# A change to a kernel

A Trainium2 kernel in Tile. Each change is traced through the code before it is run; then its result is given, and at the end why.

## The inputs

From the reference program:

~~~python
kernel_name = 'mk_conv_preact_d2_conv_nchw384_d61436'
def setup_inputs(seed: int = 0):
    np.random.seed(seed)
    _w = jnp.asarray
    def _rec_inputs():
        import jax
        import jax.numpy as jnp
        _gk = jax.random.key(seed)
        x = -0.0003483 + 1 * jax.random.normal(jax.random.fold_in(_gk, 1), (1, 384, 192, 192), jnp.float32)
        return x
    x = _rec_inputs()
    def _L0_conv_setup():
        import jax, jax.numpy as jnp
        import numpy as np
        from jax import lax
        DIM = 384
        HEADS = 8
        DS = 2
        def _topk_softmax(attn, kk):
            idx = lax.top_k(attn, kk)[1]
            mask = jax.nn.one_hot(idx, attn.shape[-1], dtype=attn.dtype).sum(-2)
            return jax.nn.softmax(jnp.where(mask > 0, attn, -jnp.inf), axis=-1)
        key = jax.random.key(seed)
        ks = jax.random.split(key, 6)
        d = DIM
        x = jax.random.normal(ks[0], (1, d, 192, 192), jnp.float32)
        w_qkv = jax.random.normal(ks[1], (3 * d, d), jnp.float32) * 0.02
        b_qkv = jnp.zeros((3 * d,), jnp.float32)
        w_dw = jax.random.normal(ks[2], (3 * d, 1, 3, 3), jnp.float32) * 0.1
        b_dw = jnp.zeros((3 * d,), jnp.float32)
        w_proj = jax.random.normal(ks[3], (d, d), jnp.float32) * 0.02
        b_proj = jnp.zeros((d,), jnp.float32)
        temperature = jnp.ones((HEADS, 1, 1), jnp.float32)
        a1 = jnp.array([0.2], jnp.float32)
        a2 = jnp.array([0.2], jnp.float32)
        a3 = jnp.array([0.2], jnp.float32)
        a4 = jnp.array([0.2], jnp.float32)
        return {'x': x, 'w_qkv': w_qkv, 'b_qkv': b_qkv, 'w_dw': w_dw, 'b_dw': b_dw, 'w_proj': w_proj, 'b_proj': b_proj, 'temperature': temperature, 'a1': a1, 'a2': a2, 'a3': a3, 'a4': a4}
    _L0_conv_all = _L0_conv_setup()
    _L0_conv_in = {k: v for k, v in _L0_conv_all.items() if k in ('w_qkv', 'b_qkv', 'w_dw', 'b_dw', 'w_proj', 'b_proj', 'temperature', 'a1', 'a2', 'a3', 'a4', )}
    del _L0_conv_all
    def _L1_conv_setup():
        import jax, jax.numpy as jnp
        import numpy as np
        STRIDE = 1
        PAD = 3
        def _dwconv(x, w, stride, pad):
            C = x.shape[1]
            return jax.lax.conv_general_dilated(x, w, window_strides=(stride, stride), padding=[(pad, pad), (pad, pad)], dimension_numbers=('NCHW', 'OIHW', 'NCHW'), feature_group_count=C)
        key = jax.random.key(seed)
        k1, k2 = jax.random.split(key)
        x = jax.random.normal(k1, (16, 384, 64, 64), dtype=jnp.float32)
        k_sz = 7
        fan_out = 1 * k_sz * k_sz
        std = np.sqrt(2.0 / fan_out).astype(np.float32)
        weight = jax.random.normal(k2, (384, 1, k_sz, k_sz), dtype=jnp.float32) * std
        return {'x': x, 'weight': weight}
    _L1_conv_all = _L1_conv_setup()
    _L1_conv_in = {k: v for k, v in _L1_conv_all.items() if k in ('weight', )}
    del _L1_conv_all
    return {
        "x": x,
        "L0_conv_w_qkv": _L0_conv_in["w_qkv"],
        "L0_conv_b_qkv": _L0_conv_in["b_qkv"],
        "L0_conv_w_dw": _L0_conv_in["w_dw"],
        "L0_conv_b_dw": _L0_conv_in["b_dw"],
        "L0_conv_w_proj": _L0_conv_in["w_proj"],
        "L0_conv_b_proj": _L0_conv_in["b_proj"],
        "L0_conv_temperature": _L0_conv_in["temperature"],
        "L0_conv_a1": _L0_conv_in["a1"],
        "L0_conv_a2": _L0_conv_in["a2"],
        "L0_conv_a3": _L0_conv_in["a3"],
        "L0_conv_a4": _L0_conv_in["a4"],
        "L1_conv_weight": _L1_conv_in["weight"],
    }
~~~

## The kernel

This version passes the check below. Parts that the changes do not touch are left out, as marked.

~~~python
from contextlib import ExitStack
import concourse.bass as bass
import concourse.tile as tile
from concourse import mybir
from concourse.masks import make_identity
from concourse._compat import with_exitstack
F32 = mybir.dt.float32
AF = mybir.ActivationFunctionType
ALU = mybir.AluOpType
AX = mybir.AxisListType
P = 128
C = 384
KT = C // P
O3 = 3 * C
CT = O3 // P
HW = 192
PS = HW // 2
# ... lines 18 to 22 left out
PR = 4
NB = PS // PR
IR = 2 * PR
BLK = IR * HW
PB = PR * PS
SUB = BLK // 512
NX = 3
GN_EPS = 1e-5
PAIR = 2 * HC
TURN = PAIR
# ... lines 33 to 41 left out
    for ct in range(KT)
# ... lines 43 to 51 left out
NT = HW // TR
# ... lines 53 to 61 left out
ONE = TOP + HALO * NQ
# ... lines 63 to 90 left out
):
# ... lines 92 to 94 left out
    const = ctx.enter_context(tc.tile_pool(name="const", bufs=1))
# ... lines 96 to 110 left out
    for kt in range(KT):
# ... lines 112 to 127 left out
    wq = const.tile([P, KT, O3], F32, name="wq")
# ... lines 129 to 158 left out
        ps = pool.tile([P, KT, n], F32, name=name)
# ... lines 160 to 172 left out
        for kt in range(KT):
# ... lines 174 to 190 left out
        ps = pool.tile([P, C], F32, name=f"af_{name}", tag=tag or f"af_{name}")
# ... lines 192 to 200 left out
    rowp = bctx.enter_context(tc.tile_pool(name="rowp", bufs=1))
    ROW = (NT + 2) * (PS + 2)
# ... lines 203 to 209 left out
    vrows, rowbuf = row_tiles(rowp, "rows", 3)
    xctx = ExitStack()
    xpool = xctx.enter_context(tc.tile_pool(name="xpool", bufs=NX))
    parkp = xctx.enter_context(tc.tile_pool(name="parkp", bufs=1))
    def load_x(b, name):
        xb = xpool.tile([P, KT, BLK], F32, name=f"{name}{b}", tag="xb")
# ... lines 216 to 236 left out
    held = {b: xpool.tile([P, KT, BLK], F32, name=f"xs{b}", tag="xb") for b in range(NX)}
# ... lines 238 to 241 left out
    more = parkp.tile([P, len(begun_qk) - 4 - len(spots), 512], F32, name="more")
# ... lines 243 to 245 left out
    rstd0 = const.tile([P, KT], F32, name="rstd0")
# ... lines 247 to 249 left out
    keep = tc.keep_in_program_order
    with tc.tile_pool(name="stp", bufs=1) as stp, tc.tile_pool(name="xsp", bufs=5) as xsp:
# ... lines 252 to 261 left out
        of = stp.tile([P, P], F32, name="of")
# ... lines 263 to 267 left out
        whole = stp.tile([P, P], F32, name="whole")
# ... lines 269 to 300 left out
        def normed(kt, ps, mid):
# ... lines 302 to 305 left out
            last = nc.vector.scalar_tensor_tensor(
                rstd, g[:, 1:2], GN_EPS, rstd, ALU.add, ALU.subtract
# ... lines 308 to 314 left out
        rest0 = (NB - NX) / NB
        most = [None] * KT
        for b in reversed(range(NB)):
            if b == NX - 1:
                most[:TWO] = [aggregate(kt, NX, NB, "most") for kt in range(TWO)]
# ... lines 320 to 333 left out
            if b < NX:
                xb = held[b][:, 0:TWO]
# ... lines 336 to 340 left out
            if b == NB - 1:
# ... lines 342 to 350 left out
        for kt in range(TWO):
            normed(kt, total(f"gs0_{kt}", 2, terms[kt]), mids[:, kt : kt + 1])
        for kt in range(TWO):
# ... lines 354 to 356 left out
        for lo, hi in ((0, 2 * C), (2 * C, O3)):
            for kt in range(TWO):
                nc.scalar.mul(wq[:, kt, lo:hi], wq[:, kt, lo:hi], rstd0[:, kt : kt + 1])
        def begin(i):
            b, ct, g = begun_qk[i]
            ps = next(large)
            rows = held[b].rearrange("p t (r c) -> p t r c", c=HW)
            for kt in range(TWO):
                keep(
                    nc.tensor.matmul(
                        ps, wq[:, kt, ct * P : (ct + 1) * P], rows[:, kt, :, g * 64 : (g + 1) * 64],
                        start=(kt == 0), stop=(kt == TWO - 1), skip_group_check=True,
# ... lines 369 to 377 left out
        kt = TWO
        mid = mids[:, kt : kt + 1]
        for b in [*range(NB - 2, NX, -2), NX, *reversed(range(NX))]:
            n = 2 if b > NX else 1
            if b == NX - 1:
                most = aggregate(kt, NX, NB, "most")
                ps = total(
                    "gs_mid0_2", 1,
                    [(sel(1, 2), means[1]), (shared[:, P:], me), (whole, most[:, 0:1])],
# ... lines 387 to 392 left out
            if b < NX:
                xb = held[b][:, kt]
# ... lines 395 to 400 left out
        ps = total("gs0_2", 2, [(sel(1, 2), ds[1]), (shared[:, P:], de), (whole, d)])
        stats0, settled = normed(kt, ps, mid)
        nc.vector.tensor_tensor(chmean[:, kt : kt + 1], d[:, 0:1], mid, ALU.add)
        bias_ps = next(small)
        def leave(ct, kt):
            keep(
                nc.tensor.matmul(
                    bias_ps[:, ct : ct + 1], wq[:, kt, ct * P : (ct + 1) * P],
                    mean0[:, kt : kt + 1], start=False, stop=(ct == CT - 1 and kt == KT - 1),
                    skip_group_check=True,
                )
            )
        keep(
            nc.tensor.matmul(
                bias_ps[:, 0:CT], ident, none, start=True, stop=False, skip_group_check=True
            )
        )
        for ct in range(2 * KT):
            for kt in range(TWO):
                leave(ct, kt)
    for i in range(3):
        w = wq[:, TWO, i * C : (i + 1) * C]
        nc.scalar.mul(w, w, rstd0[:, TWO : TWO + 1])
    with tc.issue_after(loaded):
        whole = (C - TURN) // P
        nc.sync.dma_start(
            wp[:, 0:whole], wprojT[TURN : TURN + whole * P].rearrange("(t p) o -> p t o", p=P)
        )
        over = C - TURN - whole * P
        nc.sync.dma_start(wp[0:over, whole], wprojT[C - over :])
        nc.sync.dma_start(wp[over:P, whole], wprojT[0:TURN])
# ... lines 432 to 436 left out
    def fill(dst, ct, *shape):
# ... lines 438 to 443 left out
        nc.scalar.mul(dst, src, negb[:, ct : ct + 1])
    def row_borders(tiles):
        for ct, t in enumerate(tiles):
            fill(t[:, :, 0 : PS + 2 : PS + 1], 2 * KT + ct, NT + 2, 2)
            fill(t[:, 0, :], 2 * KT + ct, PS + 2)
            fill(t[:, NT + 1, :], 2 * KT + ct, PS + 2)
# ... lines 450 to 453 left out
    def image_rows(ct, b, t0, nt):
        return bass.AP(
            x.tensor,
            x.offset + (ct * P * HW + t0 * TR + b * RB) * HW,
            [[HW * HW, P], [TR * HW, nt], [1, RB * HW]],
        )
    def convolve(i, t0, ct, xb, pin):
        b, rows = order[i], place(i)
        o = (2 * KT + ct) * P
        ps = pv.tile([P, UT, 512], F32, name=f"pv{b}_{t0}_{ct}", tag="pv")
        for u in range(UT):
            for kt in range(KT):
                pin(
                    nc.tensor.matmul(
                        ps[:, u, 0 : RB * HW], wq[:, kt, o : o + P], xb[:, u, kt, :],
# ... lines 469 to 471 left out
        pin(
            nc.vector.tensor_reduce(
                rows[ct][:, 1 + t0 : 1 + t0 + UT, 1 : PS + 1],
                ps[:, :, 0 : RB * HW].rearrange("p u (a w b) -> p u w a b", a=2, b=2),
# ... lines 476 to 479 left out
    with ExitStack() as bx:
        padp = bx.enter_context(tc.tile_pool(name="padp", bufs=1))
        qkp = bx.enter_context(tc.tile_pool(name="qkp", bufs=5))
        trp = bx.enter_context(tc.tile_pool(name="trp", bufs=1))
        gwp = bx.enter_context(tc.tile_pool(name="gwp", bufs=1))
        def weights(kt, i0, i1):
            g = gwp.tile([P, GR, GQ, TR], F32, name=f"g{kt}_{i0}", tag="g")
# ... lines 487 to 498 left out
            yield
# ... lines 500 to 527 left out
        with tc.issue_after(loaded):
            for kt in range(KT):
                cs = slice(kt * P, (kt + 1) * P)
                for f in (ONE, BOT + HALO * NQ):
# ... lines 532 to 535 left out
                    for k in range(2):
                        one = f + k == ONE
                        nc.sync.dma_start(
                            sh[f + k - TOP, cs], z[:, 0:RUN] if one else z[:, RUN : 2 * RUN]
                        )
        rings = [
            padp.tile([P, 2, 3 * PR + 2, PS + 2], F32, name=f"ring{pair}") for pair in range(KT)
# ... lines 543 to 545 left out
        def pinned(ins):
            keep(ins)
            while ins.ins.engine == mybir.EngineType.PE and between and next(between[0], between) is between:
                between.pop(0)
            return ins
        def pooled(b, ct, xb, taps):
            rows = xb.rearrange("p t (r c) -> p t r c", c=HW)
            t = ring[ct]
            r0 = 1 + b % 3 * PR
            for g in range(3):
                begun, there = sums_qk.pop((b, ct, g), (None, False))
                ps = begun
                if not there:
                    ps = next(large)
                    if begun is not None:
                        nc.scalar.copy(ps, begun)
                for kt in range(KT) if begun is None else (TWO,):
                    ins = nc.tensor.matmul(
                        ps,
                        wq[:, kt, ct * P : (ct + 1) * P],
# ... lines 566 to 568 left out
                        skip_group_check=begun is not None,
# ... lines 570 to 580 left out
                some(taps, 2)
        def biases():
# ... lines 583 to 585 left out
            nc.vector.tensor_tensor(negb, bias_ps[:, 0:CT], bq, ALU.subtract)
            nc.vector.tensor_tensor(bdb, sumd, negb, ALU.mult)
            nc.vector.tensor_tensor(bdb, bd, bdb, ALU.subtract)
            for ct in range(2 * KT):
                fill(ring[ct][:, :, 0 : PS + 2 : PS + 1], ct, 3 * PR + 2, 2)
                fill(ring[ct][:, 0, :], ct, PS + 2)
        def bordered(b, ct):
            t = ring[ct]
            row = slice(1, PS + 1)
            if b % 3 == 0 and b > 0:
                nc.scalar.copy(t[:, 3 * PR + 1, row], t[:, 1, row])
            if b == NB - 1:
                fill(t[:, 3 * PR + 1, :], ct, PS + 2)
            elif b % 3 == 2:
                nc.scalar.copy(t[:, 0, row], t[:, 3 * PR, row])
        def depthwise(b, ct, dst, pin):
            r0 = b % 3 * PR
            acc = sum_bank(b)[:, 0:C].rearrange("p (r c) -> p r c", c=PS)
            for tap in range(9):
                i, j = divmod(tap, 3)
                src = ring[ct][:, r0 + i : r0 + i + PR, j : j + PS]
                w = wd[:, ct, tap : tap + 1]
                if tap == 0:
                    pin(
                        nc.vector.tensor_scalar(
                            acc, src, w, bdb[:, ct : ct + 1], ALU.mult, ALU.add
                        )
                    )
                else:
                    into = dst if tap == 8 else acc
                    pin(nc.vector.scalar_tensor_tensor(into, src, w, acc, ALU.mult, ALU.add))
                yield
        def some(taps, n):
            for _ in range(n):
                next(taps, None)
# ... lines 621 to 623 left out
        def turned(side, turns):
            for a in range(P // Q):
                for f in range(P // Q):
                    nc.sync.dma_start(
                        side[f * Q : (f + 1) * Q].rearrange("p c (t n) -> p (c t) n", n=P)[
# ... lines 629 to 634 left out
                    yield
        def products(b, sides):
            nonlocal multiplied
            for j in range(PB // P):
                for lo in range(0, C, PAIR):
                    multiplied = keep(
                        nc.tensor.matmul(
# ... lines 642 to 645 left out
                            stop=(b == NB - 1 and j == PB // P - 1),
                            skip_group_check=True,
                        )
                    ).ins
                    yield
        nc.tensor.matmul(
            grams, z[:, RUN : RUN + P], z[:, RUN : RUN + grams.shape[1]], start=True, stop=False,
            skip_group_check=True,
        )
        multiplied = sum_pool = None
        turning = {}
        sides = {}
        def sum_bank(b):
            if sum_pool is not None:
                return sum_pool.tile([P, C], F32, name=f"acc{b}", tag="tr")
# ... lines 661 to 666 stand in the diff
                if next(waiting[0], waiting) is waiting:
                    waiting.pop(0)
                else:
                    n -= 1
        def squared(b, ct, flat):
# ... lines 672 to 680 stand in the diff
            s, t = divmod(ct, KT)
            if (b, s) not in turning:
                turning[b, s] = [
                    trp.tile(
                        [P, PB // P, KT, P], F32, name=f"turns{b}_{s}", tag=f"turns{s}"
                    ), 0
                ]
            flat = dst.rearrange("p h w -> p (h w)")
            ins = nc.vector.transpose(
                turning[b, s][0][:, :, t], flat.rearrange("p (c n) -> p c n", n=P)
# ... lines 691 to 697 stand in the diff
                    pass
        MOVED = (0, 4)
        turn_of_part = 0
        begun_dw, ready = {}, []
        def unit(b, ct, tap):
            nonlocal turn_of_part
            if tap == 0:
                begun_dw[b, ct] = qkp.tile([P, PR, PS], F32, name=f"qk{b}_{ct}", tag="qk")
            dst = begun_dw[b, ct]
            flat = dst.rearrange("p h w -> p (h w)")
            r0 = b % 3 * PR
            i, j = divmod(tap, 3)
            src = ring[ct][:, r0 + i : r0 + i + PR, j : j + PS]
            w = wd[:, ct, tap : tap + 1]
            if tap == 0:
                keep(
                    nc.scalar.activation(
                        dst, src, AF.Identity, bias=bdb[:, ct : ct + 1], scale=w
                    )
                )
            else:
                part = parts[turn_of_part % len(parts)]
                turn_of_part += 1
                keep(nc.scalar.mul(part.rearrange("p (h w) -> p h w", w=PS), src, w))
# ... lines 722 to 735 stand in the diff
                    dst = begun_dw.pop((b, ct))
# ... lines 737 to 743 stand in the diff
                        into = dst if tap == 8 else acc
                        keep(
                            nc.vector.scalar_tensor_tensor(
                                into, src, w, before, ALU.mult, ALU.add
                            )
                        )
                        before = acc
                        if tap == 8:
                            transposed(b, ct, dst)
                        yield
        def finish(b, ct, dst, taps):
            some(taps, 9)
            transposed(b, ct, dst)
            fill_in(99)
        rn = const.tile([P, 2 * KT], F32, name="rn")
        rkb = const.tile([P, C], F32, name="rkb")
        def norms():
            nc.vector.tensor_reduce(rn, ssq, AX.X, ALU.add)
            nc.gpsimd.tensor_tensor(rn, rn, halfpos, ALU.pow)
            nc.vector.tensor_scalar_max(rn, rn, 1e-12)
            nc.vector.reciprocal(rn, rn)
            tps = ptr.tile([P, C], F32, name="tps", tag="tr")
            for t in range(KT):
                keep(
                    nc.tensor.matmul(
                        tps[:, t : t + 1], hsel[:, t * P : (t + 1) * P], tmpr, start=True,
                        stop=True,
                    )
                )
            nc.vector.tensor_tensor(rn[:, 0:KT], rn[:, 0:KT], tps[:, 0:KT], ALU.mult)
# ... lines 774 to 779 stand in the diff
            for ct in range(2 * KT):
                dst, taps = None, iter(())
                if b > 0:
                    dst = qkp.tile([P, PR, PS], F32, name=f"qk{b}_{ct}", tag="qk")
                    taps = depthwise(b - 1, ct, dst, lambda ins: ins)
                if b == 0 and ct < 2:
                    if ct == 0:
                        pooled(b, 0, xb, taps)
                        pooled(b, 1, xb, taps)
                        biases()
                else:
                    pooled(b, ct, xb, taps)
                bordered(b, ct)
                if last is not None:
                    finish(*last)
# ... lines 795 to 874 stand in the diff
            product(bank_of(n), wq_of(0, 2 * pair), block_of(xbs[b], 0, 0, half), True)
            keep(nc.scalar.copy((bank_b0, bank_b1)[n % 2][:, 0:HN], bank_of(n)[:, 0:HN]))
        def second(n):
# ... lines 878 to 893 stand in the diff
        def joined(k, bank, with_, op):
            keep(nc.vector.tensor_tensor(added[:, k], bank[:, 0:HN], with_, op))
# ... lines 896 to 902 stand in the diff
                loose = weights_of(b - 1)
# ... lines 904 to 928 stand in the diff
                base(n + 1)
            joined(1, into_c, shared5[n % 2], ALU.add)
            joined(1, bank_of(n), added[:, 1], ALU.max)
            joined(0, into_b, shared5[n % 2], ALU.add)
# ... lines 933 to 952 stand in the diff
            r0 = 1 + b % 3 * PR
            wide = added.rearrange("p k (h w e) -> p k h w e", w=PS // 2, e=2)
            keep(
                nc.vector.tensor_tensor(
                    rings[pair][:, :, r0 : r0 + PR, 1 + half * (PS // 2) : 1 + (half + 1) * (PS // 2)],
                    wide[:, :, :, :, 0], wide[:, :, :, :, 1], ALU.max,
# ... lines 959 to 973 stand in the diff
        ptr = psx.enter_context(tc.tile_pool(name="ptr", bufs=3, space=PSUM))
        sum_pool = ptr
        xvb = []
        for n in range(3):
            t = xpool.tile([P, 2, UT, KT, RB * HW], F32, name=f"xv_begun{n}", tag="xb")
            for k in range(2):
                i, t0 = divmod((2 * n + k) * UT, NT)
                for kt in range(KT):
                    nc.sync.dma_start(t[:, k, :, kt], image_rows(kt, order[i], t0, UT))
                xvb += [(i, t0, ct, t[:, k]) for ct in range(KT)]
        between.append(products(NB - 3, sides.pop(NB - 3)))
        for k in range(12):
            for _ in range(min(4, len(later))):
                unit(*later.pop(0))
            convolve(*xvb.pop(0), pinned)
            some(taps, 4)
            while ready:
                transposed(*ready.pop(0))
            fill_in(99)
            if len(sides.get(NB - 2, ())) == 2:
                between.append(products(NB - 2, sides.pop(NB - 2)))
        for _ in taps:
            pass
        while ready:
            transposed(*ready.pop(0))
        fill_in(99)
        for _ in range(2):
            convolve(*xvb.pop(0), pinned)
        norms()
        for _ in products(NB - 1, sides.pop(NB - 1)):
            pass
        for args in xvb:
            convolve(*args, pe_keep)
        for tiles in vrows:
            row_borders(tiles)
    xctx.close()
    def attention(ap):
# ... lines 1011 to 1018 left out
        nc.vector.tensor_tensor(scaled[0:PAIR], grams[0:PAIR], rkb[0:PAIR], ALU.mult)
# ... lines 1020 to 1024 left out
        scores = nc.vector.tensor_tensor(
            att, att, rn[:, 0:KT].unsqueeze(2).to_broadcast([P, KT, HC]), ALU.mult
        )
        yield
        rank = ap.tile([P, KT, HC], F32, name="rank")
        after = ap.tile([P, HH], F32, name="after")
# ... lines 1031 to 1034 left out
        before, behind = [ap.tile([P, KT, HC], F32, name=n) for n in ("before", "behind")]
        for mt in range(KT):
# ... lines 1037 to 1044 left out
            yield
# ... lines 1046 to 1049 left out
            yield
# ... lines 1051 to 1057 left out
            yield
            nc.vector.tensor_tensor(
                tri, tri, lower.unsqueeze(1).to_broadcast(full), ALU.mult
            )
            yield
            for t, order in ((before, "p s d e -> p s d e"), (behind, "p s d e -> p s e d")):
# ... lines 1064 to 1067 left out
                yield
        nc.vector.tensor_tensor(rank, before, behind, ALU.subtract)
# ... lines 1070 to 1074 left out
        nc.vector.scalar_tensor_tensor(
            rank[:, :, 0:HH], rank[:, :, 0:HH], float(HH), firsts, ALU.add, ALU.subtract
        )
        yield
# ... lines 1079 to 1082 left out
        nc.vector.tensor_tensor(ex, att, top.unsqueeze(2).to_broadcast(row3), ALU.subtract)
        nc.scalar.activation(ex, ex, AF.Exp)
        yield
        mix = ap.tile(row3, F32, name="mix")
        for i, kk in enumerate(KKS):
            em = ap.tile(row3, F32, name=f"em{i}", tag="em")
            nc.vector.scalar_tensor_tensor(em, rank, float(kk), ex, ALU.is_lt, ALU.mult)
            rs = ap.tile([P, KT], F32, name=f"rs{i}", tag="rs")
            nc.vector.tensor_reduce(rs, em, AX.X, ALU.add)
            nc.vector.reciprocal(rs, rs)
            nc.vector.tensor_scalar_mul(rs, rs, aw[:, i : i + 1])
            rsb = rs.unsqueeze(2).to_broadcast(row3)
            if i == 0:
                nc.vector.tensor_tensor(mix, em, rsb, ALU.mult)
            else:
                nc.vector.tensor_tensor(em, em, rsb, ALU.mult)
                nc.vector.tensor_tensor(mix, mix, em, ALU.add)
            yield
# ... lines 1101 to 1105 left out
        yield "last"
# ... lines 1107 to 1120 left out
    rowp2 = dx.enter_context(tc.tile_pool(name="rowp2", bufs=1))
    vp = dx.enter_context(tc.tile_pool(name="vp", bufs=6))
    xp2 = dx.enter_context(tc.tile_pool(name="xp2", bufs=3))
    xvp = dx.enter_context(tc.tile_pool(name="xvp", bufs=1))
    xvs = xvp.tile([P, NT, KT, RB * HW], F32, name="xv")
    H = PBC // 2
    vrows += row_tiles(rowp2, "rows2", 2)[0]
    for tiles in vrows[3:]:
        row_borders(tiles)
    def load_v(i, t0):
        xb = xvs[:, t0 : t0 + UT]
        for kt in range(KT):
# ... lines 1133 to 1135 left out
    def depthwise_v(i, ct, dys, pin=lambda ins: ins):
        b = order[i % NBC]
        if (i, ct) not in vbs:
            tag = f"vlast{i}" if i >= NBC - 1 else "vb"
            vbs[i, ct] = vp.tile(
                [P, NT, PS], F32, name=f"vb{i}_{ct}", tag=tag, bufs=KT if i >= NBC - 1 else 2 * KT
            )
        dst = vbs[i, ct]
        for dy in dys:
# ... lines 1145 to 1147 left out
            for j in range(3):
                src = rows[:, t0 : t0 + NT, j : j + PS]
                w = wd[:, 2 * KT + ct, 3 * dy + j : 3 * dy + j + 1]
                if (i, ct) in begun:
                    pin(nc.vector.scalar_tensor_tensor(dst, src, w, dst, ALU.mult, ALU.add))
                else:
                    begun.add((i, ct))
                    pin(
                        nc.vector.tensor_scalar(
                            dst, src, w, bdb[:, 2 * KT + ct : 2 * KT + ct + 1], ALU.mult, ALU.add
# ... lines 1158 to 1160 left out
    with tc.tile_pool(name="ap", bufs=1) as ap:
        chain, seen = attention(ap), []
        def advance(n):
            for _ in range(n):
                if "last" not in seen:
                    seen.append(next(chain))
# ... lines 1167 to 1174 left out
        for ct in range(KT):
            depthwise_v(1, ct, (0, 1))
        advance(99)
        xb = load_v(AHEAD, 0)
        for ct in range(KT):
            depthwise_v(AHEAD - 2, ct, (2,), keep)
            convolve(AHEAD, 0, ct, xb, keep)
        for _ in chain:
            pass
    bpm = const.tile([P, KT], F32, name="bpm")
    with tc.issue_after(settled):
        nc.vector.tensor_tensor(bpm, bp, mean0, ALU.subtract)
# ... lines 1187 to 1190 left out
    gp = dx.enter_context(tc.tile_pool(name="gp", bufs=1))
    yp = dx.enter_context(tc.tile_pool(name="yp", bufs=3))
    sxp = dx.enter_context(tc.tile_pool(name="sxp", bufs=1))
    sxs = []
    for i in range(3):
        t = sxp.tile([P, LEAD + CP * RB * RUN + LEAD], F32, name=f"sx{i}")
        nc.gpsimd.memset(t, 0.0)
        sxs.append(t)
    junk = wq[:, 0:2, 0 : RB * NT * NJ].rearrange("p k (n j) -> p k n j", j=NJ)
    def attend(i, pin=lambda ins: ins):
        b = order[i % NBC]
        vb = [vbs.pop((i, ct)).rearrange("p t c -> p (t c)") for ct in range(KT)]
        gl = gp.tile([P, KT, PBC], F32, name=f"gl{b}", tag="gl")
        for h in range(2):
            for ct in range(KT):
                dts = MEET[ct]
                ps = ptr.tile([P, C], F32, name=f"po{b}_{ct}_{h}", tag="tr")
# ... lines 1208 to 1221 left out
    def project(i, ot, gl, pin=lambda ins: ins):
        b = order[i % NBC]
        y = yp.tile([P, NT, NJ, 2], F32, name=f"y{b}_{ot}", tag="y")
        yh = y.rearrange("p (h t) j e -> p h (t j e)", h=2)
        for h in range(2):
            ps = ptr.tile([P, C], F32, name=f"pr{b}_{ot}_{h}", tag="tr")
# ... lines 1228 to 1243 left out
    def load_r(i, ot):
        if i == NBC - 1:
            return xvs[:, :, ot]
        xr = xp2.tile([P, NT, RB * HW], F32, name=f"xr{order[i % NBC]}_{ot}", tag="xr")
        nc.sync.dma_start(xr, image_rows(ot, order[i % NBC], 0, NT))
        return xr
    def residual(i, ot, y, xr, pin):
        b = order[i % NBC]
        flat = sxs[(i * KT + ot) % len(sxs)]
# ... lines 1253 to 1255 left out
        for e, f in ((1, 2), (0, 3)):
            for a in range(RB):
                pin(
                    nc.vector.tensor_tensor(
                        bass.AP(
                            flat.tensor, flat.offset + at(e) + a * RUN,
                            [flat.ap[0], [JP, NT], [1, NJ], [at(f) - at(e), 2]],
# ... lines 1263 to 1268 left out
            yield
# ... lines 1270 to 1275 left out
        for k, (e, f) in enumerate(((1, 2), (3, 0))):
            pin(
                nc.scalar.activation(
                    junk,
                    bass.AP(
                        flat.tensor, flat.offset + at(e),
                        [flat.ap[0], [at(f) - at(e), 2], [JP, RB * NT], [1, NJ]],
# ... lines 1283 to 1286 left out
            if k == 0:
                yield
        cs = slice(ot * P, (ot + 1) * P)
        def rows_of(a, nv, shift):
            o = LEAD + a * RUN + shift
            return bass.AP(
                flat.tensor, flat.offset + o, [flat.ap[0], [RB * RUN, nv], [1, RUN]]
            )
        for a in range(RB):
# ... lines 1296 to 1298 left out
            if r >= TR - HALO:
                halos.append(((r - TR + HALO) * NQ, -JP))
            if r < HALO:
                halos.append((BOT - TOP + r * NQ, JP))
# ... lines 1303 to 1314 left out
        for ct in range(KT if i > AHEAD else 0):
# ... lines 1316 to 1320 left out
        xb = load_v(i, UT)
        for ct in range(KT):
# ... lines 1323 to 1330 left out
        xb = load_v(i, 2 * UT)
# ... lines 1332 to 1338 left out
        for _ in sums[2]:
# ... lines 1340 to 1342 left out
        for ct in range(KT):
            depthwise_v(j, ct, dys[1:] if (j, ct) == (NBC - 1, 0) else dys, keep)
    before = [()] * KT
    for j in range(NBC - 2, NBC + 1):
        gl = attend(j, keep)
        after = []
# ... lines 1349 to 1358 left out
        before = after
    for ot in range(KT):
        for _ in before[ot]:
# ... lines 1362 to 1364 left out
    with ExitStack() as ex_:
        fixed = ex_.enter_context(tc.tile_pool(name="fixed", bufs=1))
        wbufs = [fixed.tile([P, CB, 2 * P], F32, name=f"w_{i}") for i in range(3)]
        early = ex_.enter_context(tc.tile_pool(name="early", bufs=1))
# ... lines 1369 to 1448 left out
        with tc.tile_pool(name="gps1", bufs=1, space=PSUM) as gps:
# ... lines 1450 to 1510 left out
        for kt in range(1, KT):
# ... lines 1512 to 1579 left out
        later = {2 * kt: kt for kt in range(1, KT)}
        for n in range(steps):
# ... lines 1582 to 1591 left out
            def sums(q, steps):
                if q not in ahead:
                    ahead[q] = pc.tile([P, 2, 512], F32, name=f"pc{n}_{q}", tag="pc")
                for k in range(2):
                    i = 2 * q + k
                    for j in steps:
                        lhs, rhs = (
# ... lines 1599 to 1690 left out
~~~

## The check

Each version is built for the chip and then run in the instruction-level simulator with its race detector on. The run must end, and the outputs must be finite and agree with the reference within bounds. A version can fail by a data race, a semaphore race, a deadlock, NaN or inf, wrong values, a read of memory that it has not written, or a refusal by the build. The simulator fills memory that was never written with NaN and refuses most reads of bytes that still belong to an earlier tile. Tile gives a tile its slot at its first write; tiles of one tag take their slots in the order in which the code first writes them, while other ready work may be reordered; a deadlock over slots is found when the kernel is built. The race detector takes semaphore waits and drains, with what follows from them, as order. Queue order serves between TensorE's matmuls and transposes, except in the row-tile case below; on another engine it does not order a compute instruction's write after an earlier compute instruction's read, whatever the distance. It also counts as data races, when nothing orders them, two engines on one PSUM bank and 32-partition quadrant, reads included; two matmuls from different row tiles of one tiling mode into one bank and quadrant; and two Pool instructions in which different Q7 cores both read or both write the same 16 partitions, the cores being counted from each operand's start partition. A wait on an engine's compute instruction covers its earlier compute instructions. Most reads of SBUF or PSUM bytes last written under another tensor's name are refused, padding included.

## Change 1, to the kernel above

~~~diff
--- before.py
+++ after.py
@@ -661,6 +661,7 @@
             return next(small) if b == 0 else bank_r
         def pe_keep(ins):
             return keep(ins) if ins.ins.engine == mybir.EngineType.PE else ins
+        odd_side = rowbuf[:, 3 * KT * ROW - PB // P * C :].rearrange("p (c n) -> p c n", n=C)
         waiting = []
         def fill_in(n):
             while n > 0 and waiting:
@@ -672,9 +673,12 @@
             squares(b, ct, flat)
             yield
         def sided(b, s, turns):
-            side = trp.tile(
-                [P, PB // P, C], F32, name=f"qkT{b}_{s}", tag=f"qkT{s}", bufs=2 - s
-            )
+            if s == 1 and b % 2 == 1:
+                side = odd_side
+            else:
+                side = trp.tile(
+                    [P, PB // P, C], F32, name=f"qkT{b}_{s}", tag=f"qkT{s}", bufs=2 - s
+                )
             sides.setdefault(b, []).append(side)
             yield from turned(side, turns)
         def transposed(b, ct, dst):
@@ -691,7 +695,7 @@
             )
             if b > 0:
                 keep(ins)
-            waiting.insert(0, squared(b, ct, flat))
+            waiting.append(squared(b, ct, flat))
             turning[b, s][1] += 1
             if turning[b, s][1] == KT:
                 for _ in sided(b, s, turning.pop((b, s))[0]):
@@ -722,14 +726,18 @@
                 keep(nc.gpsimd.tensor_tensor(flat, flat, part, ALU.add))
             if tap == 8:
                 ready.append((b, ct, dst))
-        def moved(b, s):
-            whole = [(b - 1, 0, 3 * (s - 3)), (b - 2, 4, 3 * s)][s < 3]
-            first = {2: 1, 4: 2, 5: 3, 1: 5}.get(s)
-            out = [(*whole[:2], whole[2] + k) for k in range(3)]
-            if first is not None:
-                out += [(b - 1 - (s < 2), first, k) for k in range(AHEAD_TAPS)]
-            return [u for u in out if u[0] > 0]
-        AHEAD_TAPS = 2
+        AHEAD_TAPS = (9, 2, 2, 3, 9, 3)
+        UNITS = [
+            [(0, 3), (3, 2), (5, 0), (5, 1)],
+            [(0, 4), (0, 5), (5, 2), (4, 0), (4, 1)],
+            [(0, 6), (0, 7), (0, 8), (4, 2), (4, 3), (4, 4)],
+            [(4, 5), (4, 6), (4, 7), (4, 8)],
+            [(1, 0), (1, 1), (0, 0), (0, 1)],
+            [(0, 2), (2, 0), (2, 1), (3, 0), (3, 1)],
+        ]
+        def units_of(b, s):
+            b -= 1 + (s < 4)
+            return [(b, ct, tap) for ct, tap in UNITS[s]] if b > 0 else []
         def summed_up():
             for b in range(1, NB):
                 for ct in (1, 2, 3, 5):
@@ -737,7 +745,7 @@
                     r0 = b % 3 * PR
                     acc = sum_bank(b)[:, 0:C].rearrange("p (r c) -> p r c", c=PS)
                     before = dst
-                    for tap in range(AHEAD_TAPS, 9):
+                    for tap in range(AHEAD_TAPS[ct], 9):
                         i, j = divmod(tap, 3)
                         src = ring[ct][:, r0 + i : r0 + i + PR, j : j + PS]
                         w = wd[:, ct, tap : tap + 1]
@@ -774,6 +782,71 @@
             along_free(rkb, rn[:, KT : 2 * KT], ptr, "rk", "tr", keep)
         def weights_of(b):
             return weights(*pieces[b]) if b < len(pieces) else iter(())
+        flat = more.rearrange("p k n -> p (k n)")
+        HN = PB
+        parts = [flat[:, k * HN : (k + 1) * HN] for k in range(4)]
+        parts += [rowbuf[:, (12 + k) * HN : (13 + k) * HN] for k in range(3)]
+        combos = flat[:, 4 * HN : 4 * HN + KT * 5 * P].rearrange(
+            "p (o k n) -> p o k n", k=5, n=P
+        )
+        mixes = [
+            rowbuf[:, k * 4 * HN : (k + 1) * 4 * HN].rearrange("p (k n) -> p k n", n=HN)
+            for k in range(2)
+        ]
+        shared5 = [rowbuf[:, (8 + k) * HN : (9 + k) * HN] for k in range(2)]
+        added = rowbuf[:, 10 * HN : 12 * HN].rearrange("p (k n) -> p k n", n=HN)
+        ratio = const.tile([P, 2], F32, name="ratio")
+        def wq_of(kt, ct):
+            return wq[:, kt, ct * P : (ct + 1) * P]
+        def combined():
+            keep(nc.vector.reciprocal(ratio, rstd0[:, 0:2]))
+            keep(nc.vector.tensor_tensor(ratio[:, 0:1], ratio[:, 0:1], rstd0[:, 1:2], ALU.mult))
+            keep(nc.vector.tensor_tensor(ratio[:, 1:2], ratio[:, 1:2], rstd0[:, 0:1], ALU.mult))
+            for pair in range(KT):
+                one, two = 2 * pair, 2 * pair + 1
+                s1, s2, s3, s4, a22 = [combos[:, pair, k] for k in range(5)]
+                tt = nc.gpsimd.tensor_tensor
+                keep(nc.gpsimd.tensor_scalar_mul(a22, wq_of(1, two), ratio[:, 1:2]))
+                keep(tt(s1, wq_of(0, two), a22, ALU.add))
+                keep(tt(s2, s1, wq_of(0, one), ALU.subtract))
+                keep(tt(s3, wq_of(0, one), wq_of(0, two), ALU.subtract))
+                keep(nc.gpsimd.tensor_scalar_mul(s4, s2, ratio[:, 0:1]))
+                keep(tt(s4, wq_of(1, one), s4, ALU.subtract))
+                keep(nc.gpsimd.tensor_scalar_mul(a22, a22, -1.0))
+        groups = [(b, pair, half) for b in range(2, NB) for half in range(2) for pair in range(KT)]
+        xbs = {2: held[2]}
+        def block_of(xb, kt, s, half):
+            return xb[:, kt].rearrange("p (h s w) -> p s h w", s=2, w=HW)[
+                :, s, :, half * PS : (half + 1) * PS
+            ]
+        def prescaled(b, half):
+            keep(
+                nc.scalar.mul(
+                    mixes[half][:, 0:2].rearrange("p k (h w) -> p k h w", w=PS),
+                    xbs[b][:, 1].rearrange("p (h s w) -> p s h w", s=2, w=HW)[
+                        :, :, :, half * PS : (half + 1) * PS
+                    ],
+                    ratio[:, 0:1],
+                )
+            )
+        def mixed(b, half):
+            t4, t2, t1, t3 = [
+                mixes[half][:, k].rearrange("p (h w) -> p h w", w=PS)
+                for k in range(4)
+            ]
+            b11, b12 = [block_of(xbs[b], 0, s, half) for s in range(2)]
+            tt = nc.gpsimd.tensor_tensor
+            keep(tt(t1, b12, b11, ALU.subtract))
+            keep(tt(t3, t2, b12, ALU.subtract))
+            yield
+            keep(tt(t2, t3, b11, ALU.add))
+            keep(tt(t4, t2, t4, ALU.subtract))
+        def product(ps, lhs, rhs, start=False):
+            keep(
+                nc.tensor.matmul(
+                    ps[:, 0:HN], lhs, rhs, start=start, stop=True, skip_group_check=True
+                )
+            )
         last = None
         for b in range(2):
             xb = held.pop(b)
@@ -795,80 +868,22 @@
                     last = None
                 if b > 0:
                     last = b - 1, ct, dst, taps
+                if b == 1 and ct == 2:
+                    combined()
+                    prescaled(2, 0)
+                    for _ in mixed(2, 0):
+                        pass
             if b == 0:
                 with tc.issue_after(stats0):
                     for _ in weights_of(b):
                         pass
         finish(*last)
-        flat = more.rearrange("p k n -> p (k n)")
-        HN = PB
-        parts = [flat[:, k * HN : (k + 1) * HN] for k in range(4)]
-        parts += [rowbuf[:, (16 + k) * HN : (17 + k) * HN] for k in range(2)]
-        combos = flat[:, 4 * HN : 4 * HN + KT * 5 * P].rearrange(
-            "p (o k n) -> p o k n", k=5, n=P
-        )
-        mixes = [
-            rowbuf[:, k * 4 * HN : (k + 1) * 4 * HN].rearrange("p (k n) -> p k n", n=HN)
-            for k in range(3)
-        ]
-        shared5 = [rowbuf[:, (12 + k) * HN : (13 + k) * HN] for k in range(2)]
-        added = rowbuf[:, 14 * HN : 16 * HN].rearrange("p (k n) -> p k n", n=HN)
-        ratio = const.tile([P, 2], F32, name="ratio")
-        keep(nc.vector.reciprocal(ratio, rstd0[:, 0:2]))
-        keep(nc.vector.tensor_tensor(ratio[:, 0:1], ratio[:, 0:1], rstd0[:, 1:2], ALU.mult))
-        keep(nc.vector.tensor_tensor(ratio[:, 1:2], ratio[:, 1:2], rstd0[:, 0:1], ALU.mult))
-        def wq_of(kt, ct):
-            return wq[:, kt, ct * P : (ct + 1) * P]
-        for pair in range(KT):
-            one, two = 2 * pair, 2 * pair + 1
-            s1, s2, s3, s4, a22 = [combos[:, pair, k] for k in range(5)]
-            tt = nc.gpsimd.tensor_tensor
-            keep(nc.gpsimd.tensor_scalar_mul(a22, wq_of(1, two), ratio[:, 1:2]))
-            keep(tt(s1, wq_of(0, two), a22, ALU.add))
-            keep(tt(s2, s1, wq_of(0, one), ALU.subtract))
-            keep(tt(s3, wq_of(0, one), wq_of(0, two), ALU.subtract))
-            keep(nc.gpsimd.tensor_scalar_mul(s4, s2, ratio[:, 0:1]))
-            keep(tt(s4, wq_of(1, one), s4, ALU.subtract))
-            keep(nc.gpsimd.tensor_scalar_mul(a22, a22, -1.0))
-        groups = [(b, pair, half) for b in range(2, NB) for pair in range(KT) for half in range(2)]
-        xbs = {2: held.pop(2)}
-        def block_of(xb, kt, s, half):
-            return xb[:, kt].rearrange("p (h s w) -> p s h w", s=2, w=HW)[
-                :, s, :, half * PS : (half + 1) * PS
-            ]
-        def prescaled(b, half):
-            keep(
-                nc.scalar.mul(
-                    mixes[(2 * b + half) % 3][:, 0:2].rearrange("p k (h w) -> p k h w", w=PS),
-                    xbs[b][:, 1].rearrange("p (h s w) -> p s h w", s=2, w=HW)[
-                        :, :, :, half * PS : (half + 1) * PS
-                    ],
-                    ratio[:, 0:1],
-                )
-            )
-        def mixed(b, half):
-            t4, t2, t1, t3 = [
-                mixes[(2 * b + half) % 3][:, k].rearrange("p (h w) -> p h w", w=PS)
-                for k in range(4)
-            ]
-            b11, b12 = [block_of(xbs[b], 0, s, half) for s in range(2)]
-            tt = nc.gpsimd.tensor_tensor
-            keep(tt(t1, b12, b11, ALU.subtract))
-            keep(tt(t3, t2, b12, ALU.subtract))
-            yield
-            keep(tt(t2, t3, b11, ALU.add))
-            keep(tt(t4, t2, t4, ALU.subtract))
-        def product(ps, lhs, rhs, start=False):
-            keep(
-                nc.tensor.matmul(
-                    ps[:, 0:HN], lhs, rhs, start=start, stop=True, skip_group_check=True
-                )
-            )
+        held.clear()
         def bank_of(n):
             return (bank_x, bank_y)[n % 2]
         def share(n):
             b, pair, half = groups[n]
-            product(bank_of(n), combos[:, pair, 0], mixes[(2 * b + half) % 3][:, 2], True)
+            product(bank_of(n), combos[:, pair, 0], mixes[half][:, 2], True)
             keep(nc.scalar.copy(shared5[n % 2], bank_of(n)[:, 0:HN]))
         def base(n):
             b, pair, half = groups[n]
@@ -878,16 +893,10 @@
             b, pair, half = groups[n]
             product(bank_of(n), wq_of(1, 2 * pair), block_of(xbs[b], 1, 0, half))
         taps = summed_up()
-        rate = (5, 4, 5, 5, 4, 5)
+        rate = (4, 5, 4, 4, 5, 4)
         grammed = iter(())
         loose = iter(())
         mixing = iter(())
-        prescaled(2, 0)
-        for _ in mixed(2, 0):
-            pass
-        prescaled(2, 1)
-        mixing = mixed(2, 1)
-        next(mixing)
         share(0)
         base(0)
         second(0)
@@ -896,7 +905,7 @@
         for n, (b, pair, half) in enumerate(groups):
             s = n % 6
             more_to_come = n + 1 < len(groups)
-            units = moved(b, s) if b > 2 or s > 1 else []
+            units = units_of(b, s)
             if s == 0:
                 if b + 1 < NB:
                     xbs[b + 1] = load_x(b + 1, "xq")
@@ -904,25 +913,39 @@
                 if b > 2:
                     grammed = products(b - 3, sides.pop(b - 3))
             one, two = 2 * pair, 2 * pair + 1
-            t4, t2, t1, t3 = [mixes[(2 * b + half) % 3][:, k] for k in range(4)]
+            t4, t2, t1, t3 = [mixes[half][:, k] for k in range(4)]
             s1, s2, s3, s4, a22 = [combos[:, pair, k] for k in range(5)]
             into_b, into_c, into_d = (bank_b0, bank_b1)[n % 2], bank_c, bank_d
-            number = rate[s] if b > 2 or s > 3 else (2 if b == 2 and s == 3 else 0)
+            number = rate[s] if b > 2 or s == 5 else 0
+            scaling = s == 0 or (s == 3 and b + 1 < NB)
             product(into_b, s2, t2)
             keep(nc.scalar.copy(into_c[:, 0:HN], into_b[:, 0:HN]))
-            some(grammed, 4)
+            some(grammed, 1)
             product(bank_of(n), wq_of(2, one), block_of(xbs[b], 2, 0, half))
+            some(grammed, 1)
             product(into_b, s3, t3)
+            early = int(s != 4)
+            for u in units[0:early]:
+                unit(*u)
             keep(nc.scalar.copy(into_d[:, 0:HN], into_b[:, 0:HN]))
             if more_to_come:
                 share(n + 1)
-            if s % 2 == 0 and (b > 2 or s > 0):
-                bb, p = (b, s // 2 - 1) if s else (b - 1, KT - 1)
+            if scaling:
+                mixing = (b, 1) if s == 0 else (b + 1, 0)
+                prescaled(*mixing)
+                mixing = mixed(*mixing)
+            if s in (1, 4):
+                for _ in mixing:
+                    pass
+            if s in (4, 5) or (s == 0 and b > 2):
+                bb, p = (b, s - 4) if s else (b - 1, KT - 1)
                 bordered(bb, 2 * p)
                 bordered(bb, 2 * p + 1)
             product(into_c, s4, block_of(xbs[b], 1, 1, half))
             product(into_c, wq_of(2, one), block_of(xbs[b], 2, 1, half))
-            for u in units[0:2]:
+            fill_in(1 + (s > 3))
+            first = early if scaling else early + 1 + (s < 4)
+            for u in units[early:first]:
                 unit(*u)
             product(into_b, wq_of(2, two), block_of(xbs[b], 2, 1, half))
             if more_to_come:
@@ -933,20 +956,12 @@
             some(taps, min(1, number))
             product(into_d, a22, t4)
             product(into_d, wq_of(2, two), block_of(xbs[b], 2, 0, half))
-            fill_in(2)
-            if b + 1 < NB and s in (3, 5):
-                prescaled(b + 1, int(s == 5))
-            for u in units[2:]:
+            if scaling:
+                next(mixing)
+            for u in units[first:]:
                 unit(*u)
-            if s == 0:
-                for _ in mixing:
-                    pass
-            elif s in (1, 2):
+            if s in (2, 5):
                 next(loose, None)
-            elif b + 1 < NB:
-                if s in (3, 5):
-                    mixing = mixed(b + 1, int(s == 5))
-                next(mixing, None)
             if more_to_come:
                 second(n + 1)
             joined(0, into_d, added[:, 0], ALU.max)
@@ -959,15 +974,15 @@
                 )
             )
             some(taps, max(0, number - 1))
-            if s in (0, 3):
-                while ready:
-                    transposed(*ready.pop(0))
+            if ready and s in (3, 4):
+                transposed(*ready.pop(0))
         xbs.clear()
-        bordered(NB - 1, 2 * KT - 2)
-        bordered(NB - 1, 2 * KT - 1)
-        later = [u for s in range(3) for u in moved(NB, s)]
+        for ct in (4, 5):
+            bordered(NB - 1, ct)
+        later = [u for s in range(3) for u in units_of(NB, s)]
+        later += [(NB - 1, 1, k) for k in range(AHEAD_TAPS[1])] + units_of(NB, 3)
         for ct in (2, 0, 3, 5, 4):
-            later += [(NB - 1, ct, k) for k in range(9 if ct in MOVED else AHEAD_TAPS)]
+            later += [(NB - 1, ct, k) for k in range(AHEAD_TAPS[ct])]
         some(taps, 3)
         qx.close()
         pv = psx.enter_context(tc.tile_pool(name="pv", bufs=2, space=PSUM))
~~~

### Trace

1. The diff, in order.
 - `odd_side`: the last `PB // P * C` = 1152 columns of rowbuf, viewed [P,3,384].
 - `sided`: odd blocks with s=1 use `odd_side`; the others keep tag qkT{s}.
 - `waiting.append` replaces `insert(0, ...)`.
 - `moved` gives way to `UNITS`/`units_of`; `AHEAD_TAPS` becomes per-ct; `summed_up` starts at `AHEAD_TAPS[ct]`.
 - `parts`, `combos`, `mixes`, `shared5`, `added` and `ratio` move ahead of the b<2 loop; mixes drop from 3 to 2, parts grow from 6 to 7. `combined()`, `prescaled(2,0)` and `mixed(2,0)` run at b==1, ct==2.
 - `groups` runs half outside pair; `rate`, `grammed`, `mixing`, `bordered`, `fill_in` and `transposed` are retimed.
 - The tail's `later` list is rebuilt.

2. Does the new rowbuf map overlap? HN = PB = 384. mixes take 0..3072, shared5 3072..3840, added 3840..4608, parts[4:7] 4608..5760. The xv_begun tile likely fills the same KT*BLK = 4608 words as the other tiles of its tag: 2*UT*3*384 then gives UT=2. load_v at 0, UT and 2*UT gives NT=6. ROW = 8*98 = 784, so 3*KT*ROW = 7056 and odd_side is 5904..7056. They are disjoint. row_tiles is left out; its size as exactly 3*KT*ROW is taken from the slice. In `more`, 4*384 + 1920 = 3456 words, as before.

3. Can the tail's convolve results be hit by rowbuf scratch? xvb covers i=0 and 1. With set-major rows, sets 0 and 1 end at 4704; the last interior word of set 1 is 3920+6*98+96 = 4604, below parts[4] at 4608. Row 7, from 4606, is a border, filled by `row_borders` after all units and after `products(NB-1)`. place(i) is left out; nothing printed puts i=0 or 1 in set 2.

4. Does early `combined()` overwrite parked sums still to be read? combos lie in `more`, which holds sums for begun_qk. That list's body is left out. `pooled(1, 0, ...)` and `pooled(1, 1, ...)` run in the trips before and pop the last of them. The printed lines show no later reader.

5. Mixes by half. s=0..2 use mixes[0], s=3..5 mixes[1]. At s=0, `prescaled(b, 1)` writes mixes[1], last read at s=5 of b-1; mixed finishes at s=1; `share(n + 1)` first reads it at s=2. At s=3, mixes[0] is refilled for b+1 (x loaded at s=0), last read at s=2, finished at s=4, first read by share at s=5. For b=23, s=3 is not scaling, and the s=4 loop over an exhausted generator does nothing. b=2, half 0 is built in step 4's place.

6. Units against taps. Block B has units at s=4,5 of group B+1 and s=0..3 of group B+2; `b > 0` drops the rest. Taps per block: 7+7+6+6 = 26; the rates 4+5+4+4+5+4 sum to 26. Starting at b=2, s=5, cumulative counts are 4, 8, 13, 17, 21, 26. ct1 starts at s=5 (units at s=4), ct2 at s=0 (units s=5), ct3 at s=2 (last unit s=0), ct5 at s=3 (last unit s=1). ct0 and ct4 get all nine taps from units, finishing at s=2 and s=3, and are transposed at s=3 and s=4.

7. Ring hazards. Block B+2 overwrites B-1, whose last row feeds B's taps 0..2. Pair p is written at the end of s=p. Pair 0: ct0's tap 2 and ct1's tap 2 are at s=5 of group B+1. Pair 1: (3,2) and ct2's tap 2, the eighth tap, are at s=0. Pair 2: (5,2) at s=1; is (4,2) at s=2 too late? early=1, first=3, so (4,2) goes out in `units[first:]`, ahead of the last join and the ring write of that trip. Closed by that position, with Tile tracking the WAR.
 B+1 is complete for pair p at s=3+p; `bordered` runs at s=4, s=5 and next s=0, ahead of those taps 6..8. Row 0's rewrite for B+2 comes at s>=4, after B's top taps.

8. Slots of tag qk, bufs=5: could a first write sit ahead of the squares that free its slot? First-write order is 1,0,2,3,5,4. squared yields once. Queue entries: ct1 at s=0, ct2 at s=2, ct3 and ct0 at s=3, ct5 and ct4 at s=4. `fill_in(1 + (s > 3))` issues ct1 at s=1, ct2 at s=3, ct3 and ct0 at s=4, ct5 and ct4 at s=5, each before that trip's later units. (4,0) at s=1 comes in units[3:], after ct1's squares. The next (1,0) at s=4 needs ct0, already issued; next ct3 at s=5 needs ct5, also issued. At most five are live. FIFO append is what makes this hold.

9. Sides. products has 3*(384/96) = 12 yields (8 heads of 48, PAIR=96); two per trip over six trips gives exactly 12 by s=5. sided(B,1) is at group B+2, s=4, while products(B-1) is still running there, hence the second buffer. odd_side is rewritten for B+2 at group B+4, s=4, after products(B) ended in group B+3; program order is right and Tile makes the DMA wait for the matmuls. qkT1 serves even blocks the same way. s=0 is appended before s=1, so operand order holds.

10. Tail. 47 units fit 12*4. `some(taps, 3)` ends ct1 of 22 exactly at tap 7, before `qx.close()`. Then four taps per k: ct3 of 22 starts at k=1, ct5 at k=3; block 23's ct1 starts at k=4 with (23,1,1) issued in that trip; ct2 at k=6, ct3 at k=8 with (3,2) just issued, ct5 at k=9 with (5,2) just issued. The 52nd tap falls in k=11. Slots: k=1's (4,0) needs ct1, squared by k=0's fill_in(99); 23's ct5 at k=8 needs 22's ct4, freed at k=5; 23's ct4 at k=9 needs 23's ct1, freed at k=6. sides[22] is full at k=5; sides[23] fills at k=8 and k=11, after products(21) drained in the first convolves.

11. Engines: unit uses ACT and Pool on SBUF only, combined/mixed Pool on SBUF, PSUM copies stay on ACT. The operand kinds are those in use before. xb slots: block b+1 reuses b-2, whose reads ended.

12. Forecast: nothing traced fails. The riskiest new access is `combined()` writing `more` at b==1, closed by the parked sums being popped before it; next is (4,2) at s=2, closed by its place before the ring write. Left-out begun_qk, place and row_tiles leave some doubt.

Verdict before the run: it passes the check (chance of passing: 82 in 100).

### Result

The version passed the check.

## Why change 1 passed

A near version deadlocked:

~~~text
DeadlockException: Deadlock detected!
Tile qk2_5_1492 (needed by I-1493, InstActivation from kernel.py::718) is waiting for a slot of tag 'qk' of pool 'qkp' (bufs=5); all of that tag's slots are held by qk1_4_1242, qk2_0_1388, qk2_1_1375, qk2_2_1433, qk2_3_1446.
Tile xq7_2039 (needed by I-2040, InstDMACopy from kernel.py::216) is waiting for a slot of tag 'xb' of pool 'xpool' (bufs=3); all of that tag's slots are held by xq4_1170, xq5_1460, xq6_1749.
If the tiles on a line above must be live at the same time, raise bufs= for their tag or give some of them another tag.
  line 1702, in kernel: with tile.TileContext(nc) as tc:
~~~

From that version to this one:

~~~diff
--- before.py
+++ after.py
@@ -944,6 +944,6 @@
             product(into_c, s4, block_of(xbs[b], 1, 1, half))
             product(into_c, wq_of(2, one), block_of(xbs[b], 2, 1, half))
-            fill_in(1)
-            first = early if scaling else early + 2
+            fill_in(1 + (s > 3))
+            first = early if scaling else early + 1 + (s < 4)
             for u in units[early:first]:
                 unit(*u)
~~~

The easiest place to break is the five slots of tag `qk`. A tile keeps its slot until its queued `squared` reader has run, and `fill_in` decides when that is.

For block 1, ct1 is queued at s=0 of group b=3, ct2 at s=2, ct3 and ct0 at s=3, ct5 and ct4 at s=4. `fill_in(1 + (s > 3))` issues ct1 at s=1, ct2 at s=3, ct3 and ct0 at s=4, and ct5 and ct4 at s=5. So when `(5, 0)` of block 2 comes at s=0 of group b=4, only block 2's ct1, ct0, ct2 and ct3 hold slots.

With `fill_in(1)` the near version issues ct3 at s=4, ct0 at s=5 and ct5 at the next s=0. ct4 would follow at s=1, after `(5, 0)`. The message names that set: qk2_5 waits for qk1_4, qk2_0, qk2_1, qk2_2 and qk2_3. `(3, 0)` of block 2, at s=5, is also written ahead of the squares that free its slot, ct5's at the next s=0; yet the message shows qk2_3 holding a slot and qk1_5 holding none, so those squares were moved ahead. Why ct4's were not is not shown, as `squares` is left out. The xq7 line is likely a consequence. The changed `first` only moves units inside a trip.

The rule comes from the message and the code: a sixth live tile of a five-slot tag whose release is written later depends on Tile moving that release ahead, and waits for ever where it does not.

On a chip. No chip run of this version is shown, and a pass in the simulator leaves that open.

The trace in hindsight. The forecast was right. Step 8 decided it: it asked about exactly the slots that deadlocked the near version and closed them with `fill_in(1 + (s > 3))`.

Step 8 closes with a false sentence, "FIFO append is what makes this hold": in the loop each `fill_in` that finds queued squares issues all of them, so `insert(0, ...)` would free the same tiles in the same trips. Step 8 has one more false clause, "next (1,0) at s=4 needs ct0": that tile is the seventh of the tag, so five slots need two releases, and ct1 at s=1 and ct2 at s=3 already give them. Its five-live count, its ct3 and ct5 claim and the tap and tail counts of steps 6 and 10 recount correctly.

Steps 2, 3 and 4 rested on left-out row_tiles, place and begun_qk; the pass settles those doubts for the checker. Step 12 ranked `combined()` as riskiest, though the near run shows the `qk` slots were the tight place.

To carry over. When a change re-times deferred readers of a rotating tag, list for each trip the first writes and the releases in code order, and check that the release each new tile needs is written before it.
